# Sending both expert picks of each token tile from paired staging rows inside the attention slot schedule

A Trainium2 kernel in raw Bass, reviewed for correctness before it was run.

## The reference

~~~python
import numpy as np
import jax
import jax.numpy as jnp
def _softmax(x, axis=-1):
    return jax.nn.softmax(x, axis=axis)
def _gelu(x):
    return jax.nn.gelu(x, approximate=True)
def _silu(x):
    return jax.nn.silu(x)
def _sigmoid(x):
    return jax.nn.sigmoid(x)
def _layernorm(x, axis=-1, eps=1e-05):
    m = jnp.mean(x, axis=axis, keepdims=True)
    v = jnp.var(x, axis=axis, keepdims=True)
    return (x - m) / jnp.sqrt(v + eps)
def _scatter_add(tgt, idx, src, axis=0):
    return tgt.at[idx].add(src)
def _segment_sum(src, seg, n):
    return jax.ops.segment_sum(src, seg, n)
kernel_name = 'mk_prb_d1_jaxref_r8_cf0fcd'
def setup_inputs(seed: int=0):
    np.random.seed(seed)
    _w = jnp.asarray
    def _L0_attn_setup():
        import jax, jax.numpy as jnp
        import numpy as np
        N_HEAD = 16
        NEG_INF = jnp.finfo(jnp.float32).min
        key = jax.random.key(seed)
        k1, k2, k3, k4 = jax.random.split(key, 4)
        B, T, C = (4, 256, 128)
        x = jax.random.normal(k1, (B, T, C), dtype=jnp.float32)
        w_attn = jax.random.normal(k2, (C, 3 * C), dtype=jnp.float32) * C ** (-0.5)
        w_proj = jax.random.normal(k3, (C, C), dtype=jnp.float32) * C ** (-0.5)
        decay_raw = jax.random.normal(k4, (N_HEAD,), dtype=jnp.float32)
        return {'x': x, 'w_attn': w_attn, 'w_proj': w_proj, 'decay_raw': decay_raw}
    _L0_attn_in = _L0_attn_setup()
    def _L0_ffn_setup():
        import jax, jax.numpy as jnp
        import numpy as np
        B, T, D = (2, 256, 128)
        E, DFF, TOPK = (8, 512, 2)
        TEMPERATURE = 1.0
        key = jax.random.key(seed)
        k_x, k_w1, k_w2, k_r = jax.random.split(key, 4)
        x = jax.random.normal(k_x, (B, T, D), dtype=jnp.float32)
        W1 = jax.random.normal(k_w1, (E, DFF, D), dtype=jnp.float32) * 0.02
        W2 = jax.random.normal(k_w2, (E, D, DFF), dtype=jnp.float32) * 0.02
        Wr = jax.random.normal(k_r, (E, D), dtype=jnp.float32) * 0.02
        return {'x': x, 'W1': W1, 'W2': W2, 'Wr': Wr}
    _L0_ffn_in = _L0_ffn_setup()
    _d = {'L0_attn_x': _L0_attn_in['x'], 'L0_attn_w_attn': _L0_attn_in['w_attn'], 'L0_attn_w_proj': _L0_attn_in['w_proj'], 'L0_attn_decay_raw': _L0_attn_in['decay_raw'], 'L0_ffn_W1': _L0_ffn_in['W1'], 'L0_ffn_W2': _L0_ffn_in['W2'], 'L0_ffn_Wr': _L0_ffn_in['Wr']}
    _x0 = _d['L0_attn_x']
    _d['L0_attn_x'] = jax.random.normal(jax.random.fold_in(jax.random.key(seed), 1), (8, 512, 128), dtype=_x0.dtype)
    del _x0
    return _d
def reference(L0_attn_x, L0_attn_w_attn, L0_attn_w_proj, L0_attn_decay_raw, L0_ffn_W1, L0_ffn_W2, L0_ffn_Wr):
    def _L0_attn_ref(x, w_attn, w_proj, decay_raw):
        import jax, jax.numpy as jnp
        import numpy as np
        N_HEAD = 16
        NEG_INF = jnp.finfo(jnp.float32).min
        B, T, C = x.shape
        H = N_HEAD
        D = C // H
        qkv = x @ w_attn
        q, k, v = jnp.split(qkv, 3, axis=-1)
        q = q.reshape(B, T, H, D).transpose(0, 2, 1, 3)
        k = k.reshape(B, T, H, D).transpose(0, 2, 1, 3)
        v = v.reshape(B, T, H, D).transpose(0, 2, 1, 3)
        idx = jnp.arange(T)
        causal = jnp.where(idx[None, :] > idx[:, None], NEG_INF, 0.0).astype(jnp.float32)
        decay = jax.nn.softplus(decay_raw)
        dist = jnp.maximum(idx[:, None] - idx[None, :], 0).astype(jnp.float32)
        log1p_dist = jnp.log1p(dist)
        logw = -jnp.log1p(decay[:, None, None] * log1p_dist)
        attn_mask = causal[None, :, :] + logw
        scores = jnp.einsum('bhqd,bhkd->bhqk', q, k) * (1.0 / jnp.sqrt(jnp.float32(D)))
        scores = scores + attn_mask[None]
        att = jax.nn.softmax(scores, axis=-1)
        y = jnp.einsum('bhqk,bhkd->bhqd', att, v)
        y = y.transpose(0, 2, 1, 3).reshape(B, T, C)
        return y @ w_proj
    def _L0_ffn_ref(x, W1, W2, Wr):
        import jax, jax.numpy as jnp
        import numpy as np
        B, T, D = (2, 256, 128)
        E, DFF, TOPK = (8, 512, 2)
        TEMPERATURE = 1.0
        logits = jnp.einsum('btd,ed->bte', x, Wr)
        probs = jax.nn.softmax(logits / TEMPERATURE, axis=-1)
        topk_vals, topk_idx = jax.lax.top_k(probs, TOPK)
        router_weights = topk_vals / topk_vals.sum(-1, keepdims=True)
        one_hot = jax.nn.one_hot(topk_idx, E, dtype=x.dtype)
        gate = jnp.einsum('btk,btke->bte', router_weights, one_hot)
        h = jax.nn.silu(jnp.einsum('btd,efd->btef', x, W1))
        y = jnp.einsum('btef,edf->bted', h, W2)
        out = jnp.einsum('bte,bted->btd', gate, y)
        return out
    x = L0_attn_x
    xn = _layernorm(x, axis=-1)
    x = x + _L0_attn_ref(xn, L0_attn_w_attn, L0_attn_w_proj, L0_attn_decay_raw) + _L0_ffn_ref(xn, L0_ffn_W1, L0_ffn_W2, L0_ffn_Wr)
    return x
_drawn_inputs = setup_inputs
def setup_inputs(seed=0):
    import zlib
    import numpy as np
    out = dict(_drawn_inputs(seed))
    spreads = {}
    factors = {}
    for name, (base, spread) in spreads.items():
        noise = np.random.default_rng([zlib.crc32(name.encode()), seed]).standard_normal(out[name].shape)
        drawn = base * np.exp(spread * noise) if base else spread * noise
        out[name] = jnp.asarray(drawn.astype(out[name].dtype))
    for name, factor in factors.items():
        out[name] = (out[name] * factor).astype(out[name].dtype)
    return out
~~~

## The kernel before

This version passed the check below.

Parts that the change does not touch are left out, as marked.

~~~python
from contextlib import ExitStack
import concourse.bass as bass
from concourse import mybir
F32 = mybir.dt.float32
F32R = mybir.dt.float32r
I32 = mybir.dt.int32
U32 = mybir.dt.uint32
BF16 = mybir.dt.bfloat16
ALU = mybir.AluOpType
ACT = mybir.ActivationFunctionType
AX = mybir.AxisListType
P = 128
BATCH, SEQ, C = 8, 512, 128
HEADS = 16
HD = C // HEADS
QUADS = 4
QROWS = P // QUADS
GROUPS = HEADS // QUADS
NGROUP = BATCH * GROUPS
TILES = SEQ // P
NTILE = BATCH * TILES
EXPERTS, DFF = 8, 512
FT = DFF // P
EPS = 1e-5
SCALE = float(HD) ** -0.5
NEG = -3.0e38
ROW_HI, ROW_LO, ROW_HI2 = 8, 16, 24
P1_UNITS = 10
P2_UNITS = 5
DVE_TILES, DVE_TILES_LAST, LAST_GROUPS = (3, 2), (1, 3, 2), 2
TILE_UNITS = {0: (0, 1), 1: (2, 3), 2: (4,), 3: (2, 3)}
TILE_COLS = {0: slice(0, 512), 1: slice(0, 384), 2: slice(0, 256), 3: slice(384, 512)}
DVE_BATCHES, POOL_BATCHES = (0, 1, 3, 4, 6, 7), (2, 5)
P1_ALL, P2_ALL = P1_UNITS * NGROUP, P2_UNITS * NGROUP
TOPK = 2
SECOND_PICK_SLOT = 3
SLOTS_USED = (BATCH * SEQ * TOPK + EXPERTS * (P - 1)) // P
SLOTS_UNROLL = 12
SLOT_LOOPS = -(-SLOTS_USED // SLOTS_UNROLL)
SLOTS = SLOT_LOOPS * SLOTS_UNROLL
RING = 6
ACT_UNROLL = 24
ROW = C + 2
TOKEN_ROW = 1 + ROW
NOWHERE = 1 << 20
NORM_PARTS = (slice(0, TILES), slice(TILES, NTILE))
PICKS_STEP, GAP_STEP = 12, 13
TWO23 = 8388608.0
LOOP_FIRST, LOOP_SLOTS, LOOP_TIMES = 5, 8, 3
LAST_SLOT = NGROUP + 5
def dve_tiles(at):
    return DVE_TILES_LAST if not at.looped and at.c >= NGROUP - LAST_GROUPS else DVE_TILES
def decay_done(at, tile):
    last_groups = 0 if dve_tiles(at) is DVE_TILES else at.c - (NGROUP - LAST_GROUPS)
    if tile in dve_tiles(at):
        return True, at.groups(len(DVE_TILES), 1 + dve_tiles(at).index(tile) + last_groups)
    return False, at.groups(4, (2, 4)[tile] - 2 * last_groups)
def slot_steps(n):
    steps = []
    def step(kind, index, limit, *more):
        if 0 <= index < limit:
            steps.append((kind, index - n, *more))
    def per_batch(kind, phase):
        if (n - phase) % GROUPS == 0:
            b = (n - phase) // GROUPS
            if 0 <= b < BATCH and b >= {"XT": 2, "QA": 1, "KA": 1}.get(kind, 0):
                steps.append((kind, b * GROUPS - n))
    step("HL", n - 1, NGROUP)
    step("P1", n, NGROUP, 0, 2)
    per_batch("V", 2)
    per_batch("YT", 8)
    step("DW", n - 3, NGROUP, (1, 3))
    step("P2", n - 2, NGROUP, 0)
    step("PV", n - 3, NGROUP, 0)
# ... lines 75 to 81 left out
    step("PV", n - 3, NGROUP, 1)
    step("P1", n, NGROUP, 4, 6)
    step("P2", n - 2, NGROUP, 2)
    step("Q", n + 1, NGROUP)
    step("PV", n - 3, NGROUP, 2)
    per_batch("XT", -3)
    step("P1", n, NGROUP, 6, 8)
    step("P2", n - 2, NGROUP, 3)
    step("MT", n - 1, NGROUP)
    step("PV", n - 3, NGROUP, 3)
    step("P1", n, NGROUP, 8, 10)
    step("NT", n - 4, NGROUP)
    step("P2", n - 2, NGROUP, 4)
    step("SC", n - SECOND_PICK_SLOT - 1, NTILE)
    if n == SECOND_PICK_SLOT:
        steps.append(("SR", 0))
    step("SL", n - SECOND_PICK_SLOT, NTILE)
    step("WL", n - NGROUP, GROUPS)
    return steps
PROLOGUE = [("KA", 0), ("QA", 0), ("K", 0), ("Q", 0)]
MISC_KINDS = ("QA", "KA", "V", "Q", "K", "MT", "NT", "YT", "PJ")
def misc_uses():
    uses = {}
    for kind, d in PROLOGUE:
        if kind in MISC_KINDS:
            uses[kind, d] = len(uses)
# ... lines 108 to 112 left out
MISC = misc_uses()
MISC_PERIOD = MISC["MT", 8 + 8] - MISC["MT", 8]
class At:
    def __init__(self, i, c):
        if isinstance(i, int):
            self.i, self.c, self.looped = 0, LOOP_SLOTS * i + c, False
        else:
            self.i, self.c, self.looped = i, c, True
    def groups(self, per, more=0):
        k = per * self.c + more
        return self.i * (per * LOOP_SLOTS) + k if self.looped else k
# ... lines 124 to 126 left out
    def misc(self, kind, more=0):
        k = MISC[kind, self.c] + more
        return self.i * MISC_PERIOD + k if self.looped else k
    def misc_before(self, kind, groups, more=0):
        k = MISC[kind, self.c - groups] + more
        return self.i * MISC_PERIOD + k if self.looped else k
    @property
    def g(self):
        return self.c % GROUPS
    def ring(self, size):
        return self.c % size
    @property
    def parity(self):
        return self.c // GROUPS % 2
def run_prologue(steps):
    for kind, d in PROLOGUE:
        if kind in steps:
            steps[kind](At(0, d))
def run_slots(eng, steps):
    def slot(i, c, n):
        for kind, d, *more in slot_steps(n):
# ... lines 148 to 157 left out
def build(nc, x_in, w_attn, w_proj, decay_raw, w1t, w2t, wrt, out):
    with ExitStack() as ctx:
        def sb(name, shape, dt=F32):
            return ctx.enter_context(nc.sbuf_tensor(name, shape, dt))
        def sem(name):
            return ctx.enter_context(nc.semaphore(name))
        xt_dram = nc.dram_tensor("xt_dram", (BATCH - 2, P, SEQ), F32).ap()
        rows_dram = nc.dram_tensor("rows_dram", (SLOTS * P, ROW), F32).ap()
        picked_dram = nc.dram_tensor("picked_dram", (BATCH * SEQ * TOPK, C), F32).ap()
        ps1 = ctx.enter_context(nc.psum_tensor("ps1", [P, 2, 512], F32))
        ps2 = ctx.enter_context(nc.psum_tensor("ps2", [P, 2, 2, 512], F32))
        psO = ctx.enter_context(nc.psum_tensor("psO", [P, 512], F32))
        psM = ctx.enter_context(nc.psum_tensor("psM", [P, 512], F32))
# ... lines 171 to 226 left out
        past = early(SLOTS, EXPERTS)
        slot_expert = early(SLOTS)
        empty_row = early(ROW)
        top1, top2, best, gap_exp, place = (early(NTILE) for _ in range(5))
        xt_early = early(BATCH - 2, SEQ)
        picked = probs[:].rearrange("p a u k -> p (a u k)")[:, 0:NTILE * TOPK * C].rearrange(
            "p (t k c) -> p t k c", k=TOPK, c=C)
        hidden_t = probs[:].rearrange("p a u k -> p (a u k)")[:, NTILE * TOPK * C:NTILE * TOPK * C + 2 * DFF].rearrange(
            "p (r f) -> p r f", f=DFF)
        send_rows = [sb(f"send_rows{r}", [P, TOKEN_ROW]) for r in range(2)]
        slot_rows = [k_heads[0][:].bitcast(F32).rearrange("p q s -> p (q s)")[:, j * ROW:(j + 1) * ROW]
                     for j in range(RING)]
        slot_xt, slot_y8 = (values[:].rearrange("p a t h r -> p (a t h r)")[:, a:a + n * P].rearrange(
            "p (r c) -> p r c", c=P) for a, n in ((0, 2), (2 * P, RING)))
        slot_y = [slot_y8[:, j] for j in range(RING)]
        o_rows = sb("o_rows", [P, 2, SEQ])
        rden = sb("rden", [P, TILES, QUADS])
        rank = sb("rank", [P, EXPERTS])
        gate1 = sb("gate1", [P, NTILE])
        gate2 = sb("gate2", [P, NTILE])
        n_slots = sb("n_slots", [P, EXPERTS])
        ends_a = sb("ends_a", [P, EXPERTS])
        ends_b = sb("ends_b", [P, EXPERTS])
        places = sb("places", [P, TOPK, NTILE], I32)
        row_ids = sb("row_ids", [P, TOPK, NTILE], I32)
        expert_at = sb("expert_at", [P, SLOTS], I32)
        consts_dma = sem("consts_dma")
# ... lines 254 to 285 left out
        w2_dma = sem("w2_dma")
        start_xt_full = sem("start_xt_full")
        start_xt_ready = sem("start_xt_ready")
        xt_loaded = sem("xt_loaded")
        logits_full = sem("logits_full")
        logits_ready = sem("logits_ready")
        filled = sem("filled")
        counts_full = sem("counts_full")
        rows_ready = sem("rows_ready")
        rows_sent = sem("rows_sent")
        send_loaded = [sem(f"send_loaded{r}") for r in range(2)]
        second_sent = [sem(f"second_sent{r}") for r in range(2)]
        slot_table = sem("slot_table")
        rows_loaded = [sem(f"rows_loaded{j}") for j in range(RING)]
        slot_xt_full = sem("slot_xt_full")
        slot_xt_ready = sem("slot_xt_ready")
        up_full = sem("up_full")
        hidden_ready = sem("hidden_ready")
        down_full = sem("down_full")
        y_ready = sem("y_ready")
        y_sent = [sem(f"y_sent{j}") for j in range(RING)]
# ... lines 307 to 331 left out
        def add_picked(engine, eng, batches, summed):
            for n, b in enumerate(batches):
                x = x_all[:, b * TILES:(b + 1) * TILES, :]
                eng.wait_ge(picked_loaded[b], 16)
                for k in range(TOPK):
                    engine.tensor_tensor(x, x, picked[:, b * TILES:(b + 1) * TILES, k, :], ALU.add
                                         ).then_inc(summed, 1)
                    eng.wait_ge(summed, TOPK * n + k + 1)
        with nc.Block() as block:
            @block.sync
            def _(sp):
                def x_rows(b):
                    return x_in[b].rearrange("(t p) c -> p t c", p=P)
                sp.dma_start(x_all[:, 0:TILES, :], x_rows(0)).then_inc(first_x_loaded, 16)
                sp.dma_start(w_qkv[:], w_attn).then_inc(consts_dma, 16)
                sp.dma_start(wr[:], wrt).then_inc(consts_dma, 16)
# ... lines 348 to 357 left out
                def k_step(at):
                    sp.wait_ge(misc_free, at.misc("K", 1))
                    for quad in range(QUADS):
                        rows = slice(quad * QROWS, (quad + 1) * QROWS)
                        sp.dma_start(k_heads[at.ring(4)][rows, quad, :].bitcast(F32),
                                     k_rows[rows, at.ring(2), :].bitcast(F32)).then_inc(k_loaded, 16)
                def xt_step(at):
                    sp.wait_ge(xt_stored, 16 * (BATCH - 2))
                    sp.wait_ge(misc_free, at.misc_before("K", GROUPS + 1, 1))
                    sp.dma_start(xt[:, at.parity, :],
                                 xt_dram[bass.ds(at.batches(1, -2), 1)].rearrange("b p s -> p (b s)")
                                 ).then_inc(xt_loaded, 16)
                run_prologue({"K": k_step})
                for b in range(2, BATCH):
                    sp.wait_ge(start_xt_ready, b + 1)
                    sp.dma_start(xt_dram[b - 2], xt_early[:, b - 2, :]).then_inc(xt_stored, 16)
                def send_load(at):
                    r = at.ring(2)
                    if at.looped or at.c >= 2:
                        sp.wait_ge(second_sent[r], at.groups(8, -8 * r))
                    sp.wait_ge(rows_ready, 2)
                    sp.dma_start(send_rows[r][:], xn_all[:, bass.ds(at.groups(1), 1), :].rearrange("p a c -> p (a c)")
                                 ).then_inc(send_loaded[r], 16)
                def weights_load(at):
                    last = At(0, NGROUP - GROUPS + at.c)
                    sp.wait_ge(pool_probs, decay_done(last, 0 if 1 in dve_tiles(last) else 1)[1])
                    sp.wait_ge(dve_probs, decay_done(last, 2)[1])
                    if at.c >= 2:
                        sp.dma_start(*w2_parts[at.c - 2]).then_inc(w2_dma, 16)
                run_slots(sp, {"K": k_step, "XT": xt_step, "SL": send_load, "WL": weights_load})
                def load_rows(i, j):
                    sp.dma_start(slot_rows[j], rows_dram[bass.ds(i * (RING * P) + j * P, P), :]
                                 ).then_inc(rows_loaded[j], 16)
                def load_w1(i, j):
                    start = sp.value_load(expert_at[0:1, bass.ds(i * RING + j, 1)], min_val=0,
                                          max_val=(EXPERTS - 1) * DFF)
                    sp.dma_start(slot_w1[j], w1t[:, bass.ds(start, DFF)]).then_inc(w1_loaded[j], 16)
                sp.wait_ge(slot_table, 6)
                for j in range(RING):
                    load_w1(0, j)
                sp.wait_ge(rows_sent, 16 * NTILE)
                for sent in second_sent:
                    sp.wait_ge(sent, 8 * NTILE)
                for j in range(RING):
                    load_rows(0, j)
                with sp.Fori(1, SLOTS // RING) as i:
                    for j in range(RING):
                        sp.wait_ge(y_sent[j], i * 16)
                        load_rows(i, j)
                        load_w1(i, j)
                for j in range(RING):
                    sp.wait_ge(y_sent[j], 16 * (SLOTS // RING))
                for b in range(BATCH):
                    sp.dma_start(picked[:, b * TILES:(b + 1) * TILES].rearrange("p t k c -> p t (k c)"),
                                 picked_dram.rearrange("(b t p k) c -> b p t (k c)", b=BATCH, t=TILES, k=TOPK)[b]
                                 ).then_inc(picked_loaded[b], 16)
                for b in range(BATCH):
                    if b in DVE_BATCHES:
                        sp.wait_ge(dve_summed, TOPK * (DVE_BATCHES.index(b) + 1))
                    else:
                        sp.wait_ge(pool_summed, TOPK * (POOL_BATCHES.index(b) + 1))
                    sp.dma_start(out[b].rearrange("(t p) c -> p t c", p=P),
                                 x_all[:, b * TILES:(b + 1) * TILES, :]).then_inc(out_stored, 16)
                sp.wait_ge(out_stored, 16 * BATCH)
                sp.wait_ge(xt_loaded, 16 * (BATCH - 2))
            @block.gpsimd
            def _(pool):
# ... lines 425 to 429 left out
                nc.gpsimd.memset(empty_row[:], 0.0).then_inc(slot_table, 1)
                pool.wait_ge(slot_table, 1)
                nc.gpsimd.iota(empty_row[:, 0:1].bitcast(I32), pattern=[[0, 1]], base=NOWHERE, channel_multiplier=1
                               ).then_inc(slot_table, 1)
                pool.wait_ge(pool_consts, 5)
                nc.gpsimd.affine_select(out=ident[:], in_=ident[:], compare_op=ALU.is_equal, fill=0.0, base=0,
                                        pattern=[[-1, P]], channel_multiplier=1).then_inc(ident_ready, 1)
# ... lines 437 to 443 left out
                nc.gpsimd.iota(rank[:], pattern=[[-1, EXPERTS]], base=EXPERTS, channel_multiplier=0,
                               allow_small_or_imprecise_dtypes=True).then_inc(ident_ready, 1)
                pool.wait_ge(ident_ready, 1)
                nc.gpsimd.tensor_copy(ident_bf[:], ident[:]).then_inc(ident_ready, 1)
                nc.gpsimd.affine_select(out=before[:], in_=ones[:], compare_op=ALU.is_ge, fill=0.0, base=-1,
# ... lines 449 to 456 left out
                for n, tiles in enumerate(NORM_PARTS):
                    pool.wait_ge(var_ready, 3 * n + 3)
                    nc.gpsimd.tensor_tensor(rstd[:, tiles], var_eps[:, tiles], minus_half[:, tiles], ALU.pow
                                            ).then_inc(rstd_ready, 1)
                for g in range(GROUPS):
                    pool.wait_ge(wdist_ready, g + 1)
                    w = wdist[:, g * QUADS:(g + 1) * QUADS, 0:P]
                    nc.gpsimd.affine_select(out=w, in_=w, compare_op=ALU.is_ge, fill=0.0, base=0,
                                            pattern=[[0, QUADS], [1, P]], channel_multiplier=-1
                                            ).then_inc(wdist_causal, 1)
                def send_row(row, sent):
                    nc.gpsimd.indirect_dma_start(
                        out=rows_dram, out_offset=bass.IndirectOffsetOnAxis(ap=row[:, 0:1].bitcast(U32), axis=0),
                        in_=row[:, 1:], in_offset=None).then_inc(sent, 16)
                pool.wait_ge(filled, 16)
                pool.wait_ge(rows_ready, 1)
                for t in range(NTILE):
                    send_row(xn_all[:, t, :], rows_sent)
                def p2_step(at, w):
                    tile = {0: 0, 1: 0, 2: 1, 3: 1}.get(w)
                    if tile is None or tile in dve_tiles(at):
                        return
                    if not at.looped and at.c < GROUPS:
                        pool.wait_ge(wdist_causal, at.c + 1)
                    pool.wait_ge(exp_ready, at.groups(P2_UNITS, w + 1))
                    apply_decay(nc.gpsimd, at, w, tile).then_inc(pool_probs, 1)
                def send_step(at):
                    pool.wait_ge(send_loaded[at.ring(2)], at.groups(8, 16 - 8 * at.ring(2)))
                    nc.gpsimd.nop(nofuse=True)
                    send_row(send_rows[at.ring(2)], second_sent[at.ring(2)])
                run_slots(pool, {"P2": p2_step, "SC": send_step})
                def slot(i, j):
                    s = i * SLOTS_UNROLL + j
                    pool.wait_ge(y_ready, s + 1)
                    nc.gpsimd.nop(nofuse=True)
                    nc.gpsimd.indirect_dma_start(
                        out=picked_dram, out_offset=bass.IndirectOffsetOnAxis(
                            ap=slot_rows[j % RING][:, 0:1].bitcast(U32), axis=0),
                        in_=slot_y[j % RING], in_offset=None, bounds_check=last_row, oob_is_err=False
                    ).then_inc(y_sent[j % RING], 16)
                last_row = nc.gpsimd.to_reg(BATCH * SEQ * TOPK - 1)
                with pool.Fori(0, SLOT_LOOPS) as i:
                    for j in range(SLOTS_UNROLL):
                        slot(i, j)
                add_picked(nc.gpsimd, pool, POOL_BATCHES, pool_summed)
            @block.scalar
            def _(act):
# ... lines 504 to 523 left out
                def q_step(at):
                    act.wait_ge(misc_full, at.misc("Q", 1))
                    nc.scalar.activation(q_rows[:, at.ring(4), :], psM[:], ACT.Copy).then_inc(misc_free, 1)
                def k_step(at):
                    act.wait_ge(misc_full, at.misc("K", 1))
# ... lines 529 to 535 left out
                def p2_step(at, w):
                    act.wait_ge(p2_full, at.groups(P2_UNITS, w + 1))
                    nc.scalar.activation(probs[:, at.ring(2), w, :],
                                         ps2[:, (at.c * P2_UNITS + w) % 2].rearrange("p a b -> p (a b)"),
                                         ACT.Exp).then_inc(exp_ready, 1)
                def pv_step(at, chunk):
                    if chunk == 3:
                        act.wait_ge(pv_full, at.groups(1, 1))
                        nc.scalar.activation(o_rows[:, at.ring(2), :], psO[:], ACT.Copy).then_inc(o_ready, 1)
                def yt_step(at):
                    act.wait_ge(misc_full, at.misc("YT", 1))
# ... lines 547 to 549 left out
                for b in range(BATCH):
                    act.wait_ge(start_xt_full, b + 1)
                    nc.scalar.activation(xt_start(b), ps1[:, b % 2], ACT.Copy).then_inc(start_xt_ready, 1)
                    if b == 0:
                        act.wait_ge(row_masks, 1)
# ... lines 555 to 564 left out
                def slot(i, j):
                    s = i * ACT_UNROLL + j
                    act.wait_ge(up_full, s + 1)
                    if not isinstance(s, int) or s >= 2:
                        act.wait_ge(down_full, s - 1)
                    nc.scalar.activation(hidden_t[:, j % 2], ps1[:, j % 2], ACT.Silu).then_inc(hidden_ready, 1)
                for j in range(ACT_UNROLL):
                    slot(0, j)
# ... lines 573 to 576 left out
            def _(dve):
# ... lines 578 to 601 left out
                for n, (tiles, loaded) in enumerate(zip(NORM_PARTS, (first_x_loaded, x_loaded))):
# ... lines 603 to 607 left out
                    even, odd = stats[:, tiles, 0:3], stats[:, tiles, 3:6]
                    m, gap, var = mean[:, tiles], between[:, tiles], var_eps[:, tiles]
                    v.tensor_tensor(m, even[:, :, 1], odd[:, :, 1], ALU.add)
                    v.tensor_tensor(gap, even[:, :, 1], odd[:, :, 1], ALU.subtract)
                    v.tensor_tensor(var, even[:, :, 2], odd[:, :, 2], ALU.add).then_inc(var_ready, 1)
                    dve.wait_ge(var_ready, 3 * n + 1)
                    v.tensor_scalar(m, m, 0.5, None, ALU.mult)
                    v.tensor_tensor(gap, gap, gap, ALU.mult)
                    v.tensor_scalar(var, var, 1.0 / C, EPS, ALU.mult, ALU.add).then_inc(var_ready, 1)
                    dve.wait_ge(var_ready, 3 * n + 2)
                    v.scalar_tensor_tensor(out=var, in0=gap, scalar=0.25, in1=var, op0=ALU.mult, op1=ALU.add
                                           ).then_inc(var_ready, 1)
                def normalise(b):
                    for t in range(b * TILES, (b + 1) * TILES):
                        last = v.tensor_scalar(xn_all[:, t, 3:], x_all[:, t, :], mean[:, t:t + 1],
                                               rstd[:, t:t + 1], ALU.subtract, ALU.mult)
                    last.then_inc(xn_ready, 1)
                def lo_step(number, hi, lo):
                    def step(at):
                        dve.wait_ge(hi_ready, at.batches(2, number))
                        nc.vector.tensor_tensor(lo[:], psM[:], hi[:].bitcast(F32), ALU.subtract).then_inc(misc_free, 1)
                    return step
                all_heads = {"QA": lo_step(2, q_hi, q_lo), "KA": lo_step(1, k_hi, k_lo)}
                dve.wait_ge(rstd_ready, 1)
                normalise(0)
# ... lines 633 to 689 left out
                step(v.tensor_tensor(spare[:], spare[:],
                                     starts[:].rearrange("p (a e) -> p a e", a=1).broadcast_to([P, NTILE, EXPERTS]),
                                     ALU.add))
                for k, pick in enumerate((pick1, pick2)):
                    step(v.tensor_tensor(pick[:], pick[:], spare[:], ALU.mult))
                    step(v.tensor_reduce(place[:], pick[:], AX.X, ALU.add))
                    step(v.tensor_copy(places[:, k, :], place[:]))
                def set_rows(k, gate):
                    dve.wait_ge(slot_table, 5)
                    v.tensor_copy(xn_all[:, :, 0].bitcast(I32), places[:, k, :])
                    v.tensor_copy(xn_all[:, :, 1].bitcast(I32), row_ids[:, k, :])
                    v.tensor_copy(xn_all[:, :, 2], gate[:]).then_inc(rows_ready, 1)
                set_rows(0, gate1)
                def spread(t, axis, n):
                    return t.rearrange("p (a b) -> p a b", **{axis: 1}).broadcast_to([P, SLOTS, EXPERTS])
                step(v.tensor_tensor(past[:], spread(slot_no[:], "b", SLOTS), spread(ends[:], "a", EXPERTS), ALU.is_ge))
                step(v.tensor_reduce(slot_expert[:], past[:], AX.X, ALU.add))
                step(v.tensor_scalar(slot_expert[:], slot_expert[:], EXPERTS - 1.0, float(DFF), ALU.min, ALU.mult))
                v.tensor_copy(expert_at[:], slot_expert[:]).then_inc(slot_table, 1)
                def p1_step(at, u0, u1):
                    for u in range(u0, u1):
                        bank = ps1[:, u % 2]
                        r = at.ring(2)
                        dve.wait_ge(p1_full, at.groups(P1_UNITS, u + 1))
                        pair, v = u // 5, u % 5
                        if v < 2:
                            todo = [(bank[:, 0:512], neg_max[:, r, 3, 2 * pair + v:2 * pair + v + 1])]
                        elif v < 4:
                            q = 2 * pair + v - 2
                            todo = [(bank[:, 0:384], neg_max[:, r, 2, q:q + 1]),
                                    (bank[:, 384:512], neg_max[:, r, 0, q:q + 1])]
                        else:
                            todo = [(bank.rearrange("p (h k) -> p h k", h=2),
                                     neg_max[:, r, 1, 2 * pair:2 * pair + 2])]
                        for src, dst in todo:
                            last = nc.vector.tensor_reduce(dst, src, AX.X, ALU.max, negate=True)
                        last.then_inc(p1_free, 1)
                def send_second(at):
                    dve.wait_ge(rows_sent, 16 * NTILE)
                    set_rows(1, gate2)
                def hl_step(at):
                    dve.wait_ge(p1_free, at.groups(P1_UNITS, P1_UNITS))
                    r = at.ring(2)
                    hi = max_cols[:, r, :, :, 0]
                    nc.vector.tensor_copy(hi.bitcast(F32R), neg_max[:, r]).then_inc(max_hi, 1)
                    dve.wait_ge(max_hi, at.groups(1, 1))
                    nc.vector.tensor_tensor(max_cols[:, r, :, :, 1], neg_max[:, r], hi,
                                            ALU.subtract).then_inc(max_ready, 1)
                def mt_step(at):
                    dve.wait_ge(misc_full, at.misc("MT", 1))
                    q = q_rows[:, at.ring(4), :]
                    nc.vector.tensor_tensor(q, psM[:], q.bitcast(F32), ALU.add).then_inc(misc_free, 1)
                def dw_step(at, tiles):
                    if not at.looped and at.c < GROUPS:
                        dve.wait_ge(wdist_causal, at.c + 1)
                    for tile in dve_tiles(at):
                        if tile in tiles:
                            dve.wait_ge(exp_ready, at.groups(P2_UNITS, TILE_UNITS[tile][-1] + 1))
                            for w in TILE_UNITS[tile]:
                                last = apply_decay(nc.vector, at, w, tile)
                            last.then_inc(dve_probs, 1)
                def nt_step(at):
                    dve.wait_ge(misc_full, at.misc("NT", 1))
                    o = psM[:].rearrange("p (t q r) -> p t q r", t=TILES, q=QUADS)
                    nc.vector.reciprocal(rden[:], o[:, :, :, HD]).then_inc(den_ready, 1)
                    dve.wait_ge(den_ready, at.groups(1, 1))
                    c0 = at.g * QUADS * HD
                    nc.vector.tensor_tensor(
                        y[:, at.parity, :, c0:c0 + QUADS * HD].rearrange("p t (q d) -> p t q d", q=QUADS),
                        o[:, :, :, 0:HD],
                        rden[:].rearrange("p t (q a) -> p t q a", a=1).broadcast_to([P, TILES, QUADS, HD]),
                        ALU.mult).then_inc(misc_free, 1)
                def pj_step(at):
                    dve.wait_ge(misc_full, at.misc("PJ", 1))
                    x = x_all[:, bass.ds(at.batches(TILES), TILES), :]
                    nc.vector.tensor_tensor(x, psM[:].rearrange("p (t c) -> p t c", t=TILES), x,
                                            ALU.add).then_inc(misc_free, 1)
                run_slots(dve, {**all_heads, "P1": p1_step, "HL": hl_step, "MT": mt_step, "DW": dw_step, "SR": send_second, "NT": nt_step,
                                "PJ": pj_step})
                def token_copy(i, j):
                    dve.wait_ge(slot_xt_full, i * SLOTS_UNROLL + j + 1)
                    v.tensor_copy(slot_xt[:, j % 2], psM[:, 0:P]).then_inc(slot_xt_ready, 1)
                def slot(i, j, last=False):
                    s = i * SLOTS_UNROLL + j
                    if not (last and j >= SLOTS_UNROLL - 2):
                        token_copy(i, j + 2)
                    dve.wait_ge(down_full, s + 1)
# ... lines 777 to 787 left out
            def _(pe):
# ... lines 789 to 817 left out
                def rows_step(kind, hi_to, hi, lo_to, lo):
# ... lines 819 to 822 left out
                    return step
                def p1_step(at, u0, u1):
                    q = q_rows[:, at.ring(4), :]
                    k = k_heads[at.ring(4)]
# ... lines 827 to 831 left out
                    if u0 == 0:
                        pe.wait_ge(misc_free, at.misc("Q", 1))
                        pe.wait_ge(k_loaded, at.groups(64, 64))
                    for u in range(u0, u1):
                        if at.looped or at.c * P1_UNITS + u >= 2:
                            pe.wait_ge(p1_free, at.groups(P1_UNITS, u - 1))
                        bank = ps1[:, u % 2]
                        pair, v = u // 5, u % 5
# ... lines 840 to 850 left out
                        last.then_inc(p1_full, 1)
                def mt_step(at):
                    misc_use(at, "MT")
                    pe.wait_ge(max_ready, at.groups(1, 1))
                    transposes(lambda t: max_cols[:, at.ring(2), t].rearrange("p q r -> p (q r)"))
                def p2_step(at, w):
                    q = q_rows[:, at.ring(4), :]
                    k = k_heads[at.ring(4)]
                    if w == 0:
                        pe.wait_ge(misc_free, at.misc("MT", 1))
                    if at.looped or at.c * P2_UNITS + w >= 2:
                        pe.wait_ge(exp_ready, at.groups(P2_UNITS, w - 1))
                    pair = ps2[:, (at.c * P2_UNITS + w) % 2]
                    def scores(dst, tile, quad, first=True):
# ... lines 865 to 882 left out
                def pv_step(at, chunk):
                    if chunk == 0 and (at.looped or at.c > 0):
                        pe.wait_ge(o_ready, at.groups(1))
                    tile = (0, 1, 3, 2)[chunk]
                    on_dve, done = decay_done(at, tile)
                    pe.wait_ge(dve_probs if on_dve else pool_probs, done)
                    for quad in range(QUADS):
                        unit, a, n = {0: (quad // 2, quad % 2 * 512, 512), 1: (2 + quad // 2, quad % 2 * 512, 384),
# ... lines 891 to 894 left out
                    if chunk == 3:
                        last.then_inc(pv_full, 1)
                def nt_step(at):
                    misc_use(at, "NT")
                    pe.wait_ge(o_ready, at.groups(1, 1))
                    transposes(lambda t: o_rows[:, at.ring(2), t * P:(t + 1) * P])
                def yt_step(at):
                    misc_use(at, "YT")
                    transposes(lambda t: y[:, at.parity, t, :])
                def pj_step(at):
                    misc_use(at, "PJ")
                    for t in range(TILES):
                        last = mm(psM[:, t * C:(t + 1) * C], yt[:, t * P:(t + 1) * P], wo[:], start=True, stop=True)
                    last.then_inc(misc_full, 1)
                parts = {"QA": all_heads_step("QA", w_q[:]), "KA": all_heads_step("KA", w_qkv[:, C:2 * C]),
                               "V": v_step, "Q": rows_step("Q", q_hi_to, q_hi, q_lo_to, q_lo),
                               "K": rows_step("K", k_hi_to, k_hi, k_lo_to, k_lo), "P1": p1_step, "MT": mt_step, "P2": p2_step,
                               "PV": pv_step, "NT": nt_step, "YT": yt_step, "PJ": pj_step}
                for b in range(BATCH):
                    pe.wait_ge(xn_ready, b + 1)
                    if b >= 2:
                        pe.wait_ge(start_xt_ready, b - 1)
                    for t in range(TILES):
                        last = nc.tensor.transpose(ps1[:, b % 2, t * P:(t + 1) * P], xn_all[:, b * TILES + t, 3:],
                                                   ident[:])
                    last.then_inc(start_xt_full, 1)
                    if b == 0:
                        pe.wait_ge(start_xt_ready, 1)
                        run_prologue(parts)
                    else:
                        start_logits(b - 1)
                start_logits(BATCH - 1).then_inc(logits_full, 1)
                pe.wait_ge(gates_step, PICKS_STEP)
                picks = masked[:].rearrange("p t e -> p (t e)")
                mm(psO[:, 0:256], before[:], picks, start=True, stop=True)
                mm(psO[:, 256:512], ones[:], picks, start=True, stop=True).then_inc(counts_full, 1)
                run_slots(pe, parts)
                pe.wait_ge(slot_table, 6)
                pe.wait_ge(misc_free, len(MISC))
# ... lines 934 to 940 left out
                def turn_tokens(i, j):
                    s = i * SLOTS_UNROLL + j
                    pe.wait_ge(rows_loaded[j % RING], i * (SLOTS_UNROLL // RING * 16) + (j // RING + 1) * 16)
                    if positive(s, 1):
                        pe.wait_ge(slot_xt_ready, s)
                    nc.tensor.transpose(psM[:, 0:P], slot_rows[j % RING][:, 2:], ident[:]).then_inc(slot_xt_full, 1)
                def up(i, j):
                    s = i * SLOTS_UNROLL + j
# ... lines 949 to 983 left out
def kernel(L0_attn_x, L0_attn_w_attn, L0_attn_w_proj, L0_attn_decay_raw, L0_ffn_W1, L0_ffn_W2, L0_ffn_Wr):
# ... lines 985 to 998 left out
    args = [nc.dram_tensor(k, v.shape, mybir.dt.from_np(v.dtype), kind="ExternalInput").ap() for k, v in arrays.items()]
    out = nc.dram_tensor("out", (BATCH, SEQ, C), F32, kind="ExternalOutput").ap()
# ... lines 1001 to 1003 left out
~~~

## The change

The change drops the up-front burst of 32 first-pick scatters on the Pool queue and sends both picks of a token tile together, hidden under the attention slots. `xn_all` now carries two three-column heads (place, row id, gate) ahead of the 128 normalised values. SP splits each tile into two staged rows, and Pool scatters the pair to `rows_dram`. `send_tiles` moves two tiles per slot before the hardware loop and one per slot inside it, so that all 32 tiles are loaded by slot 28.

~~~diff
--- before.py
+++ after.py
@@ -32,17 +32,18 @@
 TILE_COLS = {0: slice(0, 512), 1: slice(0, 384), 2: slice(0, 256), 3: slice(384, 512)}
 DVE_BATCHES, POOL_BATCHES = (0, 1, 3, 4, 6, 7), (2, 5)
 P1_ALL, P2_ALL = P1_UNITS * NGROUP, P2_UNITS * NGROUP
 TOPK = 2
-SECOND_PICK_SLOT = 3
+SEND_AHEAD = 3
 SLOTS_USED = (BATCH * SEQ * TOPK + EXPERTS * (P - 1)) // P
 SLOTS_UNROLL = 12
 SLOT_LOOPS = -(-SLOTS_USED // SLOTS_UNROLL)
 SLOTS = SLOT_LOOPS * SLOTS_UNROLL
 RING = 6
 ACT_UNROLL = 24
 ROW = C + 2
-TOKEN_ROW = 1 + ROW
+HEAD_COLS = 3
+TOKEN_ROW = TOPK * HEAD_COLS + C
 NOWHERE = 1 << 20
 NORM_PARTS = (slice(0, TILES), slice(TILES, NTILE))
 PICKS_STEP, GAP_STEP = 12, 13
 TWO23 = 8388608.0
@@ -54,8 +55,14 @@
     last_groups = 0 if dve_tiles(at) is DVE_TILES else at.c - (NGROUP - LAST_GROUPS)
     if tile in dve_tiles(at):
         return True, at.groups(len(DVE_TILES), 1 + dve_tiles(at).index(tile) + last_groups)
     return False, at.groups(4, (2, 4)[tile] - 2 * last_groups)
+def send_tiles(n):
+    if n < 1:
+        return ()
+    if n < LOOP_FIRST:
+        return 2 * n - 2, 2 * n - 1
+    return (n + SEND_AHEAD,) if n + SEND_AHEAD < NTILE else ()
 def slot_steps(n):
     steps = []
     def step(kind, index, limit, *more):
         if 0 <= index < limit:
@@ -91,12 +98,12 @@
     step("PV", n - 3, NGROUP, 3)
     step("P1", n, NGROUP, 8, 10)
     step("NT", n - 4, NGROUP)
     step("P2", n - 2, NGROUP, 4)
-    step("SC", n - SECOND_PICK_SLOT - 1, NTILE)
-    if n == SECOND_PICK_SLOT:
-        steps.append(("SR", 0))
-    step("SL", n - SECOND_PICK_SLOT, NTILE)
+    for t in send_tiles(n - 1):
+        steps.append(("SC", t - n))
+    for t in send_tiles(n):
+        steps.append(("SL", t - n))
     step("WL", n - NGROUP, GROUPS)
     return steps
 PROLOGUE = [("KA", 0), ("QA", 0), ("K", 0), ("Q", 0)]
 MISC_KINDS = ("QA", "KA", "V", "Q", "K", "MT", "NT", "YT", "PJ")
@@ -232,9 +239,9 @@
         picked = probs[:].rearrange("p a u k -> p (a u k)")[:, 0:NTILE * TOPK * C].rearrange(
             "p (t k c) -> p t k c", k=TOPK, c=C)
         hidden_t = probs[:].rearrange("p a u k -> p (a u k)")[:, NTILE * TOPK * C:NTILE * TOPK * C + 2 * DFF].rearrange(
             "p (r f) -> p r f", f=DFF)
-        send_rows = [sb(f"send_rows{r}", [P, TOKEN_ROW]) for r in range(2)]
+        send_rows = [[sb(f"send_rows{r}{k}", [P, HEAD_COLS + C]) for k in range(TOPK)] for r in range(2)]
         slot_rows = [k_heads[0][:].bitcast(F32).rearrange("p q s -> p (q s)")[:, j * ROW:(j + 1) * ROW]
                      for j in range(RING)]
         slot_xt, slot_y8 = (values[:].rearrange("p a t h r -> p (a t h r)")[:, a:a + n * P].rearrange(
             "p (r c) -> p r c", c=P) for a, n in ((0, 2), (2 * P, RING)))
@@ -291,11 +298,10 @@
         logits_ready = sem("logits_ready")
         filled = sem("filled")
         counts_full = sem("counts_full")
         rows_ready = sem("rows_ready")
-        rows_sent = sem("rows_sent")
         send_loaded = [sem(f"send_loaded{r}") for r in range(2)]
-        second_sent = [sem(f"second_sent{r}") for r in range(2)]
+        pair_sent = [sem(f"pair_sent{r}") for r in range(2)]
         slot_table = sem("slot_table")
         rows_loaded = [sem(f"rows_loaded{j}") for j in range(RING)]
         slot_xt_full = sem("slot_xt_full")
         slot_xt_ready = sem("slot_xt_ready")
@@ -373,12 +379,14 @@
                     sp.dma_start(xt_dram[b - 2], xt_early[:, b - 2, :]).then_inc(xt_stored, 16)
                 def send_load(at):
                     r = at.ring(2)
                     if at.looped or at.c >= 2:
-                        sp.wait_ge(second_sent[r], at.groups(8, -8 * r))
+                        sp.wait_ge(pair_sent[r], at.groups(16, -16 * r))
                     sp.wait_ge(rows_ready, 2)
-                    sp.dma_start(send_rows[r][:], xn_all[:, bass.ds(at.groups(1), 1), :].rearrange("p a c -> p (a c)")
-                                 ).then_inc(send_loaded[r], 16)
+                    row = xn_all[:, bass.ds(at.groups(1), 1), :].rearrange("p a c -> p (a c)")
+                    sp.dma_start(send_rows[r][1][:], row[:, HEAD_COLS:]).then_inc(send_loaded[r], 16)
+                    sp.dma_start(send_rows[r][0][:, 0:HEAD_COLS], row[:, 0:HEAD_COLS]).then_inc(send_loaded[r], 16)
+                    sp.dma_start(send_rows[r][0][:, HEAD_COLS:], row[:, TOPK * HEAD_COLS:]).then_inc(send_loaded[r], 16)
                 def weights_load(at):
                     last = At(0, NGROUP - GROUPS + at.c)
                     sp.wait_ge(pool_probs, decay_done(last, 0 if 1 in dve_tiles(last) else 1)[1])
                     sp.wait_ge(dve_probs, decay_done(last, 2)[1])
@@ -394,11 +402,10 @@
                     sp.dma_start(slot_w1[j], w1t[:, bass.ds(start, DFF)]).then_inc(w1_loaded[j], 16)
                 sp.wait_ge(slot_table, 6)
                 for j in range(RING):
                     load_w1(0, j)
-                sp.wait_ge(rows_sent, 16 * NTILE)
-                for sent in second_sent:
-                    sp.wait_ge(sent, 8 * NTILE)
+                for sent in pair_sent:
+                    sp.wait_ge(sent, 16 * NTILE)
                 for j in range(RING):
                     load_rows(0, j)
                 with sp.Fori(1, SLOTS // RING) as i:
                     for j in range(RING):
@@ -468,11 +475,8 @@
                     nc.gpsimd.indirect_dma_start(
                         out=rows_dram, out_offset=bass.IndirectOffsetOnAxis(ap=row[:, 0:1].bitcast(U32), axis=0),
                         in_=row[:, 1:], in_offset=None).then_inc(sent, 16)
                 pool.wait_ge(filled, 16)
-                pool.wait_ge(rows_ready, 1)
-                for t in range(NTILE):
-                    send_row(xn_all[:, t, :], rows_sent)
                 def p2_step(at, w):
                     tile = {0: 0, 1: 0, 2: 1, 3: 1}.get(w)
                     if tile is None or tile in dve_tiles(at):
                         return
@@ -480,11 +484,13 @@
                         pool.wait_ge(wdist_causal, at.c + 1)
                     pool.wait_ge(exp_ready, at.groups(P2_UNITS, w + 1))
                     apply_decay(nc.gpsimd, at, w, tile).then_inc(pool_probs, 1)
                 def send_step(at):
-                    pool.wait_ge(send_loaded[at.ring(2)], at.groups(8, 16 - 8 * at.ring(2)))
+                    r = at.ring(2)
+                    pool.wait_ge(send_loaded[r], at.groups(24, 48 - 24 * r))
                     nc.gpsimd.nop(nofuse=True)
-                    send_row(send_rows[at.ring(2)], second_sent[at.ring(2)])
+                    for row in send_rows[r]:
+                        send_row(row, pair_sent[r])
                 run_slots(pool, {"P2": p2_step, "SC": send_step})
                 def slot(i, j):
                     s = i * SLOTS_UNROLL + j
                     pool.wait_ge(y_ready, s + 1)
@@ -618,9 +624,9 @@
                     v.scalar_tensor_tensor(out=var, in0=gap, scalar=0.25, in1=var, op0=ALU.mult, op1=ALU.add
                                            ).then_inc(var_ready, 1)
                 def normalise(b):
                     for t in range(b * TILES, (b + 1) * TILES):
-                        last = v.tensor_scalar(xn_all[:, t, 3:], x_all[:, t, :], mean[:, t:t + 1],
+                        last = v.tensor_scalar(xn_all[:, t, TOPK * HEAD_COLS:], x_all[:, t, :], mean[:, t:t + 1],
                                                rstd[:, t:t + 1], ALU.subtract, ALU.mult)
                     last.then_inc(xn_ready, 1)
                 def lo_step(number, hi, lo):
                     def step(at):
@@ -695,12 +701,13 @@
                     step(v.tensor_reduce(place[:], pick[:], AX.X, ALU.add))
                     step(v.tensor_copy(places[:, k, :], place[:]))
                 def set_rows(k, gate):
                     dve.wait_ge(slot_table, 5)
-                    v.tensor_copy(xn_all[:, :, 0].bitcast(I32), places[:, k, :])
-                    v.tensor_copy(xn_all[:, :, 1].bitcast(I32), row_ids[:, k, :])
-                    v.tensor_copy(xn_all[:, :, 2], gate[:]).then_inc(rows_ready, 1)
+                    v.tensor_copy(xn_all[:, :, k * HEAD_COLS].bitcast(I32), places[:, k, :])
+                    v.tensor_copy(xn_all[:, :, k * HEAD_COLS + 1].bitcast(I32), row_ids[:, k, :])
+                    v.tensor_copy(xn_all[:, :, k * HEAD_COLS + 2], gate[:]).then_inc(rows_ready, 1)
                 set_rows(0, gate1)
+                set_rows(1, gate2)
                 def spread(t, axis, n):
                     return t.rearrange("p (a b) -> p a b", **{axis: 1}).broadcast_to([P, SLOTS, EXPERTS])
                 step(v.tensor_tensor(past[:], spread(slot_no[:], "b", SLOTS), spread(ends[:], "a", EXPERTS), ALU.is_ge))
                 step(v.tensor_reduce(slot_expert[:], past[:], AX.X, ALU.add))
@@ -723,11 +730,8 @@
                                      neg_max[:, r, 1, 2 * pair:2 * pair + 2])]
                         for src, dst in todo:
                             last = nc.vector.tensor_reduce(dst, src, AX.X, ALU.max, negate=True)
                         last.then_inc(p1_free, 1)
-                def send_second(at):
-                    dve.wait_ge(rows_sent, 16 * NTILE)
-                    set_rows(1, gate2)
                 def hl_step(at):
                     dve.wait_ge(p1_free, at.groups(P1_UNITS, P1_UNITS))
                     r = at.ring(2)
                     hi = max_cols[:, r, :, :, 0]
@@ -763,9 +767,9 @@
                     dve.wait_ge(misc_full, at.misc("PJ", 1))
                     x = x_all[:, bass.ds(at.batches(TILES), TILES), :]
                     nc.vector.tensor_tensor(x, psM[:].rearrange("p (t c) -> p t c", t=TILES), x,
                                             ALU.add).then_inc(misc_free, 1)
-                run_slots(dve, {**all_heads, "P1": p1_step, "HL": hl_step, "MT": mt_step, "DW": dw_step, "SR": send_second, "NT": nt_step,
+                run_slots(dve, {**all_heads, "P1": p1_step, "HL": hl_step, "MT": mt_step, "DW": dw_step, "NT": nt_step,
                                 "PJ": pj_step})
                 def token_copy(i, j):
                     dve.wait_ge(slot_xt_full, i * SLOTS_UNROLL + j + 1)
                     v.tensor_copy(slot_xt[:, j % 2], psM[:, 0:P]).then_inc(slot_xt_ready, 1)
@@ -914,9 +918,9 @@
                     pe.wait_ge(xn_ready, b + 1)
                     if b >= 2:
                         pe.wait_ge(start_xt_ready, b - 1)
                     for t in range(TILES):
-                        last = nc.tensor.transpose(ps1[:, b % 2, t * P:(t + 1) * P], xn_all[:, b * TILES + t, 3:],
+                        last = nc.tensor.transpose(ps1[:, b % 2, t * P:(t + 1) * P], xn_all[:, b * TILES + t, TOPK * HEAD_COLS:],
                                                    ident[:])
                     last.then_inc(start_xt_full, 1)
                     if b == 0:
                         pe.wait_ge(start_xt_ready, 1)
~~~

## The check

The check is the build for the chip, then a run in the instruction-level simulator with its race detector on. The run must end, and the outputs must be finite and agree with the reference within bounds. The ways it can end:

A. it passes
B. a data race: two accesses to the same memory (SBUF, PSUM or DRAM) that nothing orders, a PSUM bank conflict among them
C. a semaphore race: a wait that different increments can meet, or an increment or clear that is not ordered with a wait and can change what the wait sees
D. deadlock or hang: instructions wait on each other for ever, whether the build finds the cycle, the simulator stops, or the run times out
E. NaN or inf turns up in an output or on the way
F. wrong values: finite, but they differ from the reference by more than the check allows
G. a read of memory that was never written or still holds another tile's data, or an access out of bounds
H. the build refuses the kernel: no space, an operand or instruction that the hardware rules do not allow, or a check of the builder such as low-precision accumulation
I. the chip stops the program with an error

## The review, before the run

**Layout.** A row is now 2·3+128 = 134 columns.
- `row[:, HEAD_COLS:]` gives 131 columns: head 2 plus values.
- `row[:, 0:HEAD_COLS]` and `row[:, TOPK * HEAD_COLS:]` give head 1 and the values.
- Both staged rows match `[P, HEAD_COLS + C]`. `normalise` and the start transposes moved to column 6. Safe.

**Heads.** Both `set_rows` calls run before `run_slots`, and each adds 1 to `rows_ready`. SP waits for 2. `places`, `row_ids`, `gate1` and `gate2` are ordinary `sb` tensors. Safe.

**Counts, each tile loaded and sent once.** For tile t = 2m+r:
- A load adds 48 to `send_loaded[r]`, and Pool waits for `groups(24, 48 - 24r)` = 48(m+1).
- A send adds 32 to `pair_sent[r]`, and SP waits for `groups(16, -16r)` = 32m.
- The final wait of 16·32 = 512 is 16 tiles of 32.
- These are full totals, so several DMAs sharing one semaphore is harmless here.

**Early slots.** In slot 2, SP's load of tile 2 waits for Pool's slot-2 send of tile 0. That send needs only the earlier load and group 0's exponentials. SP's K work comes earlier in the slot. No cycle.

**Space.** `xn_all` grows by 384 bytes per partition and the staging rows by 1048. This is probably fine, but the total is not visible.

**Least trusted: the SC steps at the loop boundary.** Slots 5 to 28 are one body of eight slots run three times (`LOOP_FIRST, LOOP_SLOTS, LOOP_TIMES = 5, 8, 3`). The step list must therefore repeat with period 8.
- SL does repeat: slots 5 to 28 each load tile n+3.
- SC lags by one slot: `for t in send_tiles(n - 1)`. At n=5 it reads `send_tiles(4)` = (6, 7), two tiles. At n=13 it reads `send_tiles(12)` = (15,), and at n=21 it reads (23,). The body cannot be right for all three trips.

If the body is traced from slots 5 to 12:
- Trip 0 sends 6, 7, 8, …, 14. Trip 1 sends 14, 15, …, 22. Trip 2 sends 22, …, 30. Slot 29 sends 31. Tiles 14 and 22 go twice.
- The first send of 14 brings `pair_sent[0]` to 256, exactly what SP needs to load tile 16 into `send_rows[0]`.
- The second send of 14 waits for `send_loaded[0]` ≥ 24·14+48 = 384, which was met a slot earlier.
- Pool's scatter then reads both `send_rows[0]` buffers while SP's three DMAs of tile 16 write them, and no semaphore orders the two.
- The extra 32 on `pair_sent[0]` also releases the load of tile 18 (threshold 288) before tile 16 has gone out, so the slip persists.

If the body is traced from a later trip (slots 13 to 20):
- Slot 5 sends only tile 7, and tile 6 is never sent.
- `pair_sent[0]` stays at 96 while SP's load of tile 8 waits for 128. Pool waits for `send_loaded[0]` ≥ 240. Both stop for ever.

The tracing lines of `run_slots` are not shown. Static `At` values are built from `LOOP_SLOTS * i + c`, and looped ones index `MISC[kind, self.c]` from the first trip. That makes the first-trip tracing the likelier one, and with it an unordered overwrite of the staging rows. Wrong rows in `rows_dram` would follow, but the race detector should speak first. A repair would make slot 5 match its later trips, for example by sending tile 6 before the loop.

Numerics are unchanged.

Chances: A 5%, B 52%, C 4%, D 29%, E 1%, F 3%, G 1%, H 5%, I 0%.

Forecast: B

## The result

The version failed with a data race.

~~~text
RaceCondition: Single-core race (core 0)
READ(send_rows00) without proper synchronization with prior op WRITE(send_rows00) that updates send_loaded0 to 416, but this READ only waited on send_loaded0 >= 384. The prior op is SDMA packets on HWDGE queue of SP (qSPDynamicHW) engines 0,1,2,3,4,5,6,7,8,9,10,11,12,13,14,15 (#124 on engine 0).
Prior Instruction I-189 :  SP DMACopy out=[dt.float32@send_rows00_set:[[131, 128], [1, 3]]] in=[dt.float32@xn_all_set:R[SP_tmp_187][[4288, 128], [1, 3]]] queue=qSPDynamicHW mode=Copy oob_is_err=True cce_op=AluOpType.bypass single_packet=False ant_dge_precooked=False  update:S[send_loaded0]+=16
Current Instruction I-894 :  PL DMACopy out=[dt.float32@rows_dram_set:[[130, 9216], [1, 130]]] in=[dt.float32@send_rows00_set+1:[[131, 128], [1, 130]], dt.uint32@send_rows00_set:[[131, 128], [1, 1]], R[Pool_last_index_892]] queue=qPoolDynamic mode=Copy oob_is_err=True cce_op=AluOpType.bypass single_packet=False ant_dge_precooked=False  update:S[pair_sent0]+=16
~~~

## The repair

A later version passed the same check. Against the failing version:

~~~diff
--- before.py
+++ after.py
@@ -93,22 +93,25 @@
     step("PV", n - 3, NGROUP, 2)
     per_batch("XT", -3)
     step("P1", n, NGROUP, 6, 8)
     step("P2", n - 2, NGROUP, 3)
     step("MT", n - 1, NGROUP)
     step("PV", n - 3, NGROUP, 3)
     step("P1", n, NGROUP, 8, 10)
     step("NT", n - 4, NGROUP)
     step("P2", n - 2, NGROUP, 4)
-    for t in send_tiles(n - 1):
-        steps.append(("SC", t - n))
+    if 1 < n < LOOP_FIRST:
+        for t in send_tiles(n - 1):
+            steps.append(("SC", t - n))
     for t in send_tiles(n):
         steps.append(("SL", t - n))
+    if LOOP_FIRST - 1 <= n < NTILE - SEND_AHEAD + 1:
+        steps.append(("SC", SEND_AHEAD - 1))
     step("WL", n - NGROUP, GROUPS)
     return steps
 PROLOGUE = [("KA", 0), ("QA", 0), ("K", 0), ("Q", 0)]
 MISC_KINDS = ("QA", "KA", "V", "Q", "K", "MT", "NT", "YT", "PJ")
 def misc_uses():
     uses = {}
     for kind, d in PROLOGUE:
         if kind in MISC_KINDS:
             uses[kind, d] = len(uses)
~~~

## Why

**The fault.** Slots 5 to 28 are one loop body of eight slots run three times (`LOOP_FIRST, LOOP_SLOTS, LOOP_TIMES = 5, 8, 3`). A step list used in that body must therefore repeat with period 8. `send_tiles` changes rate at `LOOP_FIRST`, giving two tiles per slot below it and one from it on. The load uses `send_tiles(n)`, so its change of rate falls exactly on the loop's first slot. The send uses `send_tiles(n - 1)`, so its change falls one slot later, inside the body.

At slot 5 the send step reads `send_tiles(4)`, which is tiles 6 and 7. At slots 13 and 21 it reads one tile each, 15 and 23. A body taken from slots 5 to 12 holds nine sends against eight loads:
- Trip 0 sends tiles 6 to 14.
- Trip 1 sends tiles 14 to 22.
- Trip 2 sends tiles 22 to 30.

Tiles 14 and 22 are sent twice.

**The message.**
1. Tiles 0, 2, …, 14 are eight even tiles of 32 counts each. The first send of 14 brings `pair_sent[0]` to 256.
2. SP's load of tile 16 waits for `at.groups(16, -16 * r)` = 256, so it is released. Its three DMAs raise `send_loaded[0]` from 384 to 400, 416 and 432. The second writes `send_rows[0][0][:, 0:HEAD_COLS]`. This is the `[1, 3]` write that updates the semaphore to 416.
3. Pool's first send in trip 1 is the extra send of 14. Its wait is `at.groups(24, 48 - 24 * r)` = 24·14 + 48 = 384, which tile 14's own load had already met. Its scatter reads `send_rows00` with nothing ordering it against tile 16's DMAs.

Both printed numbers, 416 and 384, come out exactly.

**The repair.** It leaves `send_tiles`, both wait formulas, the staging rows and the heads alone. Two conditions change the send.
- `if 1 < n < LOOP_FIRST:` keeps the lagging form for slots 2 to 4, which send tiles 0 to 5.
- `if LOOP_FIRST - 1 <= n < NTILE - SEND_AHEAD + 1:` adds `("SC", SEND_AHEAD - 1)`, which sends tile n+2 in slots 4 to 29.

Slot 4 thus also sends tile 6, and slots 5 to 29 send tiles 7 to 31, one each. The loop body now has eight loads and eight sends at constant offsets, and every tile is sent once. `pair_sent[0]` ends at 16·32 = 512, the value the final wait expects. In the failing version the two extra even sends would have taken it to 576, so that wait could have passed before the last even tiles landed.

This is a cure: the second read of an already released buffer is gone, and the waits are exact again. Putting the new `SC` after `SL` in the list is not itself the cure. `SL` runs only on SP and `SC` only on Pool, so their order within one slot changes neither engine's stream.

**What is not settled.** The body of `run_slots` is left out, so tracing from slots 5 to 12 is inferred. The message supports it. A body traced from slots 13 to 20 would never send tile 6, and SP would stop at tile 8's load, waiting for 128 with `pair_sent[0]` at 96. Tile 16's load could then not have happened. What values the failing version would have produced was not run.

## On a chip

Yes, it could do harm: the Trainium skill's "DMA: Bandwidth & Descriptors" says that a kernel author orders two dependent DMAs by waiting on the first one's completion semaphore, and no wait covers this pair, so the extra scatter may read a head from one tile with values from another and write them to wrong rows of `rows_dram`. If it read only tile 14's old bytes it would merely repeat a write, so the damage depends on timing. The surplus on `pair_sent0` also weakens later waits, by the code's own counts; no chip run is shown.

## The review in hindsight

The review named the cause and the letter. The deciding step was to demand that "The step list must therefore repeat with period 8" and to evaluate the lagged call at the same body position in each trip: `send_tiles(4)` gives two tiles, while `send_tiles(12)` gives one. It then predicted 256 on `pair_sent[0]`, the release of tile 16's load, and the second send of 14 passing at 384. These are the numbers behind the message.

With the tracing lines left out, it worked through both possible bodies and weighed a race against a hang. It used the looped `At` indexing to prefer the first-trip body, which was reasonable.

One gap remains. The section headed "Counts, each tile loaded and sent once" checks the final wait under the premise in its heading, with "512 is 16 tiles of 32", and under that premise it is right. Once the review had found tiles 14 and 22 sent twice, it noted the surplus for tile 18's load but did not return to the final wait. That wait would be met two even sends early, since the total becomes 576.

## What to carry to other kernels

When a schedule generated per slot is folded into a hardware loop, evaluate every step at the same body position in each trip and check that kind, count and offset agree. A step that lags another by one slot moves its change of rate by one slot too, so a change placed exactly on the loop's first slot for the producer falls inside the body for the consumer. Then count increments over all trips: one surplus send can both read a released buffer and satisfy later waits too early.
